# Rebalancing the expert-weight split over the attention steps, batching the per-quad scatter bookkeeping on GpSimd, issuing the region fills earlier and warming the Silu table

A Trainium2 kernel in raw Bass, reviewed for correctness before it was run.

## The reference

~~~python
import numpy as np
import jax
import jax.numpy as jnp
def _softmax(x, axis=-1):
    return jax.nn.softmax(x, axis=axis)
def _gelu(x):
    return jax.nn.gelu(x, approximate=True)
def _silu(x):
    return jax.nn.silu(x)
def _sigmoid(x):
    return jax.nn.sigmoid(x)
def _layernorm(x, axis=-1, eps=1e-05):
    m = jnp.mean(x, axis=axis, keepdims=True)
    v = jnp.var(x, axis=axis, keepdims=True)
    return (x - m) / jnp.sqrt(v + eps)
def _scatter_add(tgt, idx, src, axis=0):
    return tgt.at[idx].add(src)
def _segment_sum(src, seg, n):
    return jax.ops.segment_sum(src, seg, n)
kernel_name = 'mk_adj_ffn_d1_adj_r2_cf4da2'
def setup_inputs(seed: int=0):
    np.random.seed(seed)
    _w = jnp.asarray
    def _rec_inputs():
        import jax
        import jax.numpy as jnp
        _gk = jax.random.key(seed)
        x = -0.000929 + 1 * jax.random.normal(jax.random.fold_in(_gk, 1), (64, 128, 128), jnp.float32)
        _w = (1.0 + jnp.arange(128, dtype=jnp.float32)) ** (-0.5)
        _w = _w / _w.mean()
        _pij = jnp.clip(0.125 * _w[:, None] * _w[None, :], 0.0, 1.0)
        _a = jax.random.uniform(jax.random.fold_in(_gk, 2), (64, 128, 128)) < _pij
        _a = jnp.logical_or(_a, jnp.eye(128, dtype=bool))
        _af = _a.astype(jnp.float32)
        adj = _af
        return (x, adj)
    x, adj = _rec_inputs()
    def _L0_gnn_setup():
        import jax, jax.numpy as jnp
        import numpy as np
        B, N = (1, 2048)
        D_IN, D_OUT, H = (128, 128, 8)
        HD = D_OUT // H
        NEG = -9000000000000000.0
        def _xavier(key, shape):
            lim = np.sqrt(6.0 / (shape[0] + shape[1])).astype(np.float32)
            return jax.random.uniform(key, shape, jnp.float32, -lim, lim)
        key = jax.random.key(seed)
        ks = jax.random.split(key, 8)
        x = jax.random.normal(ks[0], (B, N, D_IN), jnp.float32)
        adj = (jax.random.uniform(ks[1], (B, N, N)) < 0.05).astype(jnp.float32)
        idx = jnp.arange(N)
        adj = adj.at[:, idx, idx].set(1.0)
        Wq = _xavier(ks[2], (D_IN, D_OUT))
        bq = jnp.zeros((D_OUT,), jnp.float32)
        Wk = _xavier(ks[3], (D_IN, D_OUT))
        bk = jnp.zeros((D_OUT,), jnp.float32)
        Wv = _xavier(ks[4], (D_IN, D_OUT))
        bv = jnp.zeros((D_OUT,), jnp.float32)
        Wo = _xavier(ks[5], (D_OUT, D_OUT))
        bo = jnp.zeros((D_OUT,), jnp.float32)
        return dict(x=x, adj=adj, Wq=Wq, bq=bq, Wk=Wk, bk=bk, Wv=Wv, bv=bv, Wo=Wo, bo=bo)
    _L0_gnn_all = _L0_gnn_setup()
    _L0_gnn_in = {k: v for k, v in _L0_gnn_all.items() if k in ('Wq', 'bq', 'Wk', 'bk', 'Wv', 'bv', 'Wo', 'bo')}
    del _L0_gnn_all
    def _L0_ffn_setup():
        import jax, jax.numpy as jnp
        import numpy as np
        D_MODEL = 128
        N_EXPERTS = 16
        HIDDEN = 256
        SCALE = 0.02
        key = jax.random.key(seed)
        ks = jax.random.split(key, 5)
        x = jax.random.normal(ks[0], (4, 4096, D_MODEL), dtype=jnp.float32)
        gate_w = jax.random.normal(ks[1], (D_MODEL, N_EXPERTS), dtype=jnp.float32) * SCALE
        gate_b = jnp.zeros((N_EXPERTS,), dtype=jnp.float32)
        w1 = jax.random.normal(ks[2], (N_EXPERTS, D_MODEL, HIDDEN), dtype=jnp.float32) * SCALE
        w2 = jax.random.normal(ks[3], (N_EXPERTS, D_MODEL, HIDDEN), dtype=jnp.float32) * SCALE
        w3 = jax.random.normal(ks[4], (N_EXPERTS, HIDDEN, D_MODEL), dtype=jnp.float32) * SCALE
        return {'x': x, 'gate_w': gate_w, 'gate_b': gate_b, 'w1': w1, 'w2': w2, 'w3': w3}
    _L0_ffn_all = _L0_ffn_setup()
    _L0_ffn_in = {k: v for k, v in _L0_ffn_all.items() if k in ('gate_w', 'gate_b', 'w1', 'w2', 'w3')}
    del _L0_ffn_all
    return {'x': x, 'adj': adj, 'L0_gnn_Wq': _L0_gnn_in['Wq'], 'L0_gnn_bq': _L0_gnn_in['bq'], 'L0_gnn_Wk': _L0_gnn_in['Wk'], 'L0_gnn_bk': _L0_gnn_in['bk'], 'L0_gnn_Wv': _L0_gnn_in['Wv'], 'L0_gnn_bv': _L0_gnn_in['bv'], 'L0_gnn_Wo': _L0_gnn_in['Wo'], 'L0_gnn_bo': _L0_gnn_in['bo'], 'L0_ffn_gate_w': _L0_ffn_in['gate_w'], 'L0_ffn_gate_b': _L0_ffn_in['gate_b'], 'L0_ffn_w1': _L0_ffn_in['w1'], 'L0_ffn_w2': _L0_ffn_in['w2'], 'L0_ffn_w3': _L0_ffn_in['w3']}
def reference(x, adj, L0_gnn_Wq, L0_gnn_bq, L0_gnn_Wk, L0_gnn_bk, L0_gnn_Wv, L0_gnn_bv, L0_gnn_Wo, L0_gnn_bo, L0_ffn_gate_w, L0_ffn_gate_b, L0_ffn_w1, L0_ffn_w2, L0_ffn_w3):
    import jax
    import jax.numpy as jnp
    def _L0_gnn_ref(x, adj, Wq, bq, Wk, bk, Wv, bv, Wo, bo):
        import jax, jax.numpy as jnp
        import numpy as np
        B, N = (1, 2048)
        D_IN, D_OUT, H = (128, 128, 8)
        HD = D_OUT // H
        NEG = -9000000000000000.0
        def _xavier(key, shape):
            lim = np.sqrt(6.0 / (shape[0] + shape[1])).astype(np.float32)
            return jax.random.uniform(key, shape, jnp.float32, -lim, lim)
        b, n, _ = x.shape
        def split_heads(t):
            return t.reshape(b, n, H, HD).transpose(0, 2, 1, 3)
        q = split_heads(x @ Wq + bq)
        k = split_heads(x @ Wk + bk)
        v = split_heads(x @ Wv + bv)
        scores = jnp.einsum('bhqd,bhkd->bhqk', q, k) / np.float32(np.sqrt(HD))
        scores = jnp.where(adj[:, None, :, :] > 0, scores, jnp.float32(NEG))
        attn = jax.nn.softmax(scores, axis=-1)
        out = jnp.einsum('bhqk,bhkd->bhqd', attn, v)
        out = out.transpose(0, 2, 1, 3).reshape(b, n, D_OUT)
        return out @ Wo + bo
    def _L0_ffn_ref(x, gate_w, gate_b, w1, w2, w3):
        import jax, jax.numpy as jnp
        import numpy as np
        D_MODEL = 128
        N_EXPERTS = 16
        HIDDEN = 256
        SCALE = 0.02
        n_experts = w1.shape[0]
        logits = jnp.einsum('bsd,de->bse', x, gate_w) + gate_b
        probs = jax.nn.softmax(logits, axis=-1)
        top_probs, top_idx = jax.lax.top_k(probs, 2)
        top_probs = top_probs / jnp.sum(top_probs, axis=-1, keepdims=True)
        dispatch = jnp.sum(jax.nn.one_hot(top_idx, n_experts, dtype=x.dtype) * top_probs[..., None], axis=-2)
        h1 = jnp.einsum('bsd,edh->bseh', x, w1)
        h2 = jnp.einsum('bsd,edh->bseh', x, w2)
        hidden = jax.nn.silu(h1) * h2
        expert_out = jnp.einsum('bseh,eho->bseo', hidden, w3)
        return jnp.einsum('bseo,bse->bso', expert_out, dispatch)
    x = x + _L0_gnn_ref(_layernorm(x, axis=-1), adj, L0_gnn_Wq, L0_gnn_bq, L0_gnn_Wk, L0_gnn_bk, L0_gnn_Wv, L0_gnn_bv, L0_gnn_Wo, L0_gnn_bo)
    x = x + _L0_ffn_ref(_layernorm(x, axis=-1), L0_ffn_gate_w, L0_ffn_gate_b, L0_ffn_w1, L0_ffn_w2, L0_ffn_w3)
    return x
_drawn_inputs = setup_inputs
def setup_inputs(seed=0):
    import zlib
    import numpy as np
    out = dict(_drawn_inputs(seed))
    spreads = {'L0_gnn_bq': (0.0, 0.295),
     'L0_gnn_bk': (0.0, 0.8),
     'L0_gnn_bv': (0.0, 0.1),
     'L0_gnn_bo': (0.0, 0.1),
     'L0_ffn_gate_b': (0.0, 0.8)}
    factors = {'L0_ffn_gate_w': 8.0, 'L0_ffn_w1': 8.0, 'L0_ffn_w2': 8.0, 'L0_ffn_w3': 8.0}
    for name, (base, spread) in spreads.items():
        noise = np.random.default_rng([zlib.crc32(name.encode()), seed]).standard_normal(out[name].shape)
        drawn = base * np.exp(spread * noise) if base else spread * noise
        out[name] = jnp.asarray(drawn.astype(out[name].dtype))
    for name, factor in factors.items():
        out[name] = (out[name] * factor).astype(out[name].dtype)
    return out
~~~

## The kernel before

This version passed the check below.

Parts that the change does not touch are left out, as marked.

~~~python
from contextlib import ExitStack
import concourse.bass as bass
from concourse import mybir
F32 = mybir.dt.float32
F32R = mybir.dt.float32r
BF16 = mybir.dt.bfloat16
I32 = mybir.dt.int32
U32 = mybir.dt.uint32
ALU = mybir.AluOpType
ACT = mybir.ActivationFunctionType
AX = mybir.AxisListType
P = 128
EPS = 1e-5
NEG = -9000000000000000.0
QUAD = 4
def static(v):
    return isinstance(v, int)
def wait(eng, sem, count):
    if not static(count) or count > 0:
        eng.wait_ge(sem, count)
def graph_attention_moe(nc, x, adj, wq, bq, wk, bk, wv, bv, wo, bo, gate_w, gate_b, w1, w2, w3, out):
    G, N, D = x.shape
    E, _, HID = w1.shape
    HEADS = 8
    HD = D // HEADS
    assert N == P and D == P and HID == 2 * P and HD == 16 and G % QUAD == 0
    QSCALE = float(HD) ** -0.5
    TOKENS = G * N
    TOPK = 2
    REGION = TOKENS + P
    ROW = D + 2
    NT_MAX = TOPK * TOKENS // P + E - 1
    RING = 16
    NT = -(-NT_MAX // RING) * RING
    FILL_ROW = E * REGION
    UP, DOWN = 2 * HID, 2 * D
    CHUNK = 4
    PAIRS = 8
    LAG = 4
    TILE_LOOP = RING + LAG
    NCHUNK = G // CHUNK
    X_FIRST = min(3 * CHUNK, G)
    STATS, APPLY, XT, QKV = 5, 4, 3, 2
    T_FIRST = -STATS
    T_LOOP = 14
    T_LOOP_END = T_LOOP + (G - STATS - T_LOOP) // QUAD * QUAD
    T_LAST = G - QUAD + 13
    assert T_LOOP_END > T_LOOP
    PIECE = 128
    PIECES = E * UP // PIECE
    SPLIT_FIRST = T_LAST + 1 - PIECES
    assert E * UP == G * N and UP == 2 * DOWN and X_FIRST - 2 <= SPLIT_FIRST < T_LOOP and T_LOOP_END <= T_LAST
    xs = nc.dram_tensor("slots", (E * REGION + P, ROW), F32, kind="Internal").ap()
    ys = nc.dram_tensor("expert_rows", (TOPK * TOKENS, D), F32, kind="Internal").ap()
    with ExitStack() as ctx:
        def sb(name, shape, dt=F32):
            return ctx.enter_context(nc.sbuf_tensor(name, shape, dt))
        def sem(name):
            return ctx.enter_context(nc.semaphore(name))
        bank = [ctx.enter_context(nc.psum_tensor(f"bank{i}", [P, 512], F32)) for i in range(8)]
        score_bank, pt_bank, misc_bank = bank[0:4], bank[4:6], bank[6:8]
        with ExitStack() as first_use:
            adj_all = first_use.enter_context(nc.sbuf_tensor("adj_all", [P, G * N], F32))
            w12_sb = first_use.enter_context(nc.sbuf_tensor("w12_sb", [P, E * UP], F32))
        w12_hi, w12_lo = sb("w12_hi", [P, E * UP], F32R), sb("w12_lo", [P, E * UP], F32R)
        w3_sb = sb("w3_sb", [P, E * DOWN])
        no_edge = sb("no_edge", [P, G * N], BF16)
        x_all = sb("x_all", [P, G * D])
# ... lines 69 to 151 left out
        def run_steps(eng, step):
            for t in range(T_FIRST, T_LOOP):
                step(t, t % QUAD)
            with eng.Fori(T_LOOP, T_LOOP_END - QUAD + 1, QUAD) as t:
                for k in range(QUAD):
                    step(t + k, (T_LOOP + k) % QUAD)
            for t in range(T_LOOP_END, T_LAST + 1):
                step(t, t % QUAD)
        def run_tiles(eng, tile_step):
            first, last = -2, NT + 3
            start = TILE_LOOP
            end = start + (NT - 2 - start) // RING * RING
            for t in range(first, start):
                tile_step(t, t % RING)
            with eng.Fori(start, end - RING + 1, RING) as t:
                for k in range(RING):
                    tile_step(t + k, (start + k) % RING)
            for t in range(end, last):
                tile_step(t, t % RING)
        def piece_of(t):
            i = t - SPLIT_FIRST
            if static(i):
                return slice(i * PIECE, (i + 1) * PIECE) if i >= 0 else None
            return bass.ds(i * PIECE, PIECE)
        SCATTER_STEPS = {3: (11, (0,)), 0: (12, (1,)), 1: (13, (2, 3)), 2: (0, ())}
        def quad_of(t, offset):
            if static(t):
                q = (t - offset) // QUAD
                return q if 0 <= q < G // QUAD else None
            return t
        def quad_count(t, offset, each=1):
            if static(t):
                return each * ((t - offset) // QUAD + 1)
            return (t - (offset - QUAD)) * each // QUAD if each % QUAD else (t - (offset - QUAD)) * (each // QUAD)
        block = ctx.enter_context(nc.Block())
        @block.sync
        def _(sp):
            x_v = x.rearrange("g n d -> n g d")
            adj_v = adj.rearrange("g n m -> n g m")
            xa = x_all[:, :].rearrange("p (g d) -> p g d", d=D)
            aa = adj_all[:, :].rearrange("p (g d) -> p g d", d=N)
            sp.dma_start(xa[:, 0:X_FIRST, :], x_v[:, 0:X_FIRST, :]).then_inc(s["x_first_loaded"], 16)
            for dst, src in ((wq_sb, wq), (wk_sb, wk), (wv_sb, wv), (wo_sb, wo), (gw_sb, gate_w)):
                sp.dma_start(dst[:, :], src).then_inc(s["small_loaded"], 16)
            for j, src in ((0, bq), (1, bk), (2, bv)):
                sp.dma_start(bqkv[:, j:j + 1], src.rearrange("(p a) -> p a", a=1)).then_inc(s["small_loaded"], 16)
            for dst, src in ((bo_bc, bo), (gb_bc, gate_b)):
                sp.dma_start(dst[:, :], src.rearrange("(a d) -> a d", a=1).to_broadcast([P, dst.shape[1]])
                             ).then_inc(s["small_loaded"], 16)
            sp.dma_start(aa[:, 0:X_FIRST, :], adj_v[:, 0:X_FIRST, :]).then_inc(s["adj_first_loaded"], 16)
            sp.dma_start(xa[:, X_FIRST:G, :], x_v[:, X_FIRST:G, :]).then_inc(s["x_rest_loaded"], 16)
            sp.dma_start(aa[:, X_FIRST:G, :], adj_v[:, X_FIRST:G, :]).then_inc(s["adj_rest_loaded"], 16)
            w12_v = w12_sb[:, :].rearrange("p (e n) -> p e n", e=E)
            sp.dma_start(w12_v[:, :, 0:HID], w1.rearrange("e d h -> d e h")).then_inc(s["experts_loaded"], 16)
            sp.dma_start(w12_v[:, :, HID:UP], w2.rearrange("e d h -> d e h")).then_inc(s["experts_loaded"], 16)
            w3_v = w3_sb[:, :].rearrange("p (e n) -> p e n", e=E)
            for c in range(2):
                sp.dma_start(w3_v[:, :, c * D:(c + 1) * D],
                             w3[:, c * P:(c + 1) * P, :].rearrange("e p o -> p e o")).then_inc(s["experts_loaded"], 16)
            sp.wait_ge(s["free_i_done"], 1)
            for e in range(E):
                first = sp.value_load(next_free_i[0:1, e:e + 1], min_val=e * REGION, max_val=e * REGION + TOKENS)
                sp.dma_start(xs[bass.ds(first, P), :], fill[:, :]).then_inc(s["regions_filled"], 16)
            sp.dma_start(xs[FILL_ROW:FILL_ROW + P, :], fill[:, :]).then_inc(s["regions_filled"], 16)
            for u in range(QUAD):
                sp.wait_ge(scattered[u], 16 * TOPK * (G // QUAD))
            sp.wait_ge(s["regions_filled"], 16 * (E + 1))
            sp.wait_ge(s["table_done"], 2)
            def load_tile(t, u, first_lap):
                if not first_lap:
                    wait_apart(sp, tile_scattered[u], t - u)
                row = sp.value_load(row_at[0:1, bass.ds(t, 1)], min_val=0, max_val=FILL_ROW)
                sp.dma_start(tile_in[:, u, :], xs[bass.ds(row, P), :]).then_inc(tile_loaded[u], 16)
            for t in range(RING):
                load_tile(t, t, True)
            with sp.Fori(RING, NT - RING + 1, RING) as t:
                for k in range(RING):
                    load_tile(t + k, k, False)
            for u in range(RING):
                sp.wait_ge(tile_scattered[u], 16 * (NT // RING))
            ys_v = ys[0:TOPK * TOKENS, :].rearrange("(c g p k) d -> c p g (k d)", g=CHUNK, p=P, k=TOPK)
            out_v = out.rearrange("(c g) n d -> c n g d", g=CHUNK)
            for c in range(min(PAIRS, NCHUNK)):
                sp.dma_start(pair_rows[:, c % PAIRS], ys_v[c]).then_inc(pair_loaded[c % PAIRS], 16)
            for c in range(NCHUNK):
                sp.wait_ge(s["out_done"], c + 1)
                if c + PAIRS < NCHUNK:
                    sp.dma_start(pair_rows[:, c % PAIRS], ys_v[c + PAIRS]).then_inc(pair_loaded[c % PAIRS], 16)
                sp.dma_start(out_v[c], xa[:, c * CHUNK:(c + 1) * CHUNK, :]).then_inc(s["sum_done"], 16)
            sp.wait_ge(s["sum_done"], 16 * NCHUNK)
        @block.gpsimd
        def _(pool):
# ... lines 244 to 259 left out
            g_.iota(dest[:, :, :], [[TOPK * P, QUAD], [1, TOPK]], base=0, channel_multiplier=TOPK,
                    allow_small_or_imprecise_dtypes=True).then_inc(s["const_zeroed"], 1)
            pool.wait_ge(s["const_zeroed"], 1)
            g_.affine_select(out=ident[:, :], in_=ident[:, :], compare_op=ALU.not_equal, fill=1.0, base=0,
                             pattern=[[-1, P]], channel_multiplier=1)
# ... lines 265 to 270 left out
            g_.affine_select(out=head_of[:, :], in_=head_of[:, :], compare_op=ALU.is_ge, fill=0.0, base=0,
                             pattern=[[-HD, HEADS]], channel_multiplier=1).then_inc(s["const_zeroed"], 1)
            pool.wait_ge(s["const_zeroed"], 2)
            g_.affine_select(out=head_of[:, :], in_=head_of[:, :], compare_op=ALU.is_ge, fill=0.0, base=HD - 1,
                             pattern=[[HD, HEADS]], channel_multiplier=-1).then_inc(s["const_made"], 1)
            pool.wait_ge(s["bias_done"], 1)
            def step(t, k):
                if live(t + STATS) or live(t - 2):
                    b = (k + 1) % 2
                    if live(t + STATS):
                        wait_apart(pool, s["mv1_done"], t + STATS + 1)
                    if live(t - 2):
                        wait_apart(pool, s["mv2_done"], t - 1)
                    g_.tensor_scalar(var_eps[:, b, :], mean_var[:, b, :, 1], EPS, None, ALU.add
                                     ).then_inc(s["eps_done"], 1)
                    wait_apart(pool, s["eps_done"], t - T_FIRST + 1)
                    g_.tensor_tensor(rstd[:, b, :], var_eps[:, b, :], neg_half[:, :], ALU.pow
                                     ).then_inc(s["rstd_done"], 1)
                g = t + XT
                if live(g):
                    pool.wait_ge(s["xn_done"], g + 1)
                    g_.tensor_tensor(cols(x_all, g), cols(x_all, g), bo_bc[:, :], ALU.add).then_inc(s["x_bo_done"], 1)
                offset, us = SCATTER_STEPS[k]
                if us and quad_of(t, offset) is not None:
                    if k == 3:
                        pool.wait_ge(s["gates_done"], quad_count(t, offset))
                        pool.wait_ge(s["slot_done"], quad_count(t, offset))
                    for u in us:
                        wait_apart(pool, scattered[u], quad_count(t, offset + QUAD, 16 * TOPK))
                        g = t - offset + u if static(t) else t + (u - offset)
                        g_.tensor_copy(rows[:, u, :, D], gates[:, u, :])
                        g_.tensor_copy(rows[:, u, :, D + 1].bitcast(I32), dest[:, u, :])
                        g_.tensor_copy(slot_out[:, u, :], slot[:, u, :]).then_inc(s["rows_made"], 1)
                        wait_apart(pool, s["rows_made"], g + 1)
                        g_.tensor_scalar(dest[:, u, :], dest[:, u, :], float(QUAD * P * TOPK), None, ALU.add
                                         ).then_inc(s["dest_done"], 1)
                        wait_apart(pool, s["row_data"], g + 1)
                        for c in range(TOPK):
                            g_.indirect_dma_start(
                                out=xs, out_offset=bass.IndirectOffsetOnAxis(ap=slot_out[:, u, c:c + 1], axis=0),
                                in_=rows[:, u, c, :], in_offset=None,
                                bounds_check=FILL_ROW - 1, oob_is_err=False).then_inc(scattered[u], 16)
                        wait_apart(pool, s["dest_done"], g + 1)
            run_steps(pool, step)
            def scatter_tile(t, u):
                wait_apart(pool, s["tile_out_done"], t + 1)
                g_.indirect_dma_start(
                    out=ys, out_offset=bass.IndirectOffsetOnAxis(ap=tile_in[:, u, D + 1:D + 2].bitcast(I32), axis=0),
                    in_=tile_out[:, u, :], in_offset=None,
                    bounds_check=TOPK * TOKENS - 1, oob_is_err=False).then_inc(tile_scattered[u], 16)
            with pool.Fori(0, NT - RING + 1, RING) as t:
                for u in range(RING):
                    scatter_tile(t + u, u)
        @block.vector
        def _(dve):
            v = nc.vector
            dve.wait_ge(s["const_made"], 1)
            v.memset(q_pairs[:, :, :, :], 0.0)
            v.tensor_reduce(parity[:, :], head_of[:, :].rearrange("p (j a) -> p a j", a=2), AX.X, ALU.add
                            ).then_inc(s["parity_done"], 1)
            v.tensor_scalar(neg_ident[:, :], ident[:, :], NEG, None, ALU.mult)
# ... lines 332 to 337 left out
            dve.wait_ge(s["bias_psum"], 1)
            v.tensor_tensor(bo_bc[:, :], misc_bank[0][:, 0:D], bo_bc[:, :], ALU.add).then_inc(s["bias_done"], 1)
            dve.wait_ge(s["x_first_loaded"], 16)
            def mark_absent(first, last):
                v.tensor_scalar(no_edge[:, first * N:last * N], adj_all[:, first * N:last * N], 0.0, None, ALU.is_le
                                ).then_inc(s["mask_done"], 1)
            def route_top2(t):
                wait_apart(dve, s["logit_done"], t - 4)
                for u in range(QUAD):
                    v.max(top_val[:, u, :], logits[:, u, :]).then_inc(s["top_val_done"], 1)
                for u in range(QUAD):
                    wait_apart(dve, s["top_val_done"], t - 8 + u + 1)
                    v.max_index(top_idx[:, u, :], top_val[:, u, :], logits[:, u, :]).then_inc(s["top_idx_done"], 1)
                v.tensor_tensor(gap[:, :], top_val[:, :, 1], top_val[:, :, 0], ALU.subtract).then_inc(s["gap_done"], 1)
            def route_onehot(t):
                dve.wait_ge(s["top_idx_done"], t - 5)
                v.tensor_copy(top_f[:, :].rearrange("p (u c) -> p u c", c=TOPK), top_idx[:, :, 0:TOPK]
                              ).then_inc(s["top_f_done"], 1)
                dve.wait_ge(s["top_f_done"], quad_count(t, 9))
                v.tensor_tensor(onehot[:, :, :, :].rearrange("p u c e -> p (u c) e"),
                                expert_iota[:, :].unsqueeze(1).to_broadcast([P, QUAD * TOPK, E]),
                                top_f[:, :].unsqueeze(2).to_broadcast([P, QUAD * TOPK, E]), ALU.is_equal
                                ).then_inc(s["onehot_done"], 1)
                dve.wait_ge(s["onehot_done"], quad_count(t, 9))
                v.tensor_tensor(chosen[:, :, :], onehot[:, :, 0, :], onehot[:, :, 1, :], ALU.add
                                ).then_inc(s["chosen_done"], 1)
            def route_slots(t, misc):
                q = quad_count(t, 10)
                rank = misc[:, 256:256 + (QUAD + 1) * E].rearrange("p (u e) -> p u e", e=E)
                dve.wait_ge(s["rank_psum"], q)
                wait(dve, s["free_done"], quad_count(t, 10 + QUAD))
                v.tensor_tensor(place[:, :, :], rank[:, 0:QUAD, :],
                                next_free[:, :].unsqueeze(1).to_broadcast([P, QUAD, E]), ALU.add
                                ).then_inc(s["place_done"], 1)
                dve.wait_ge(s["place_done"], q)
                v.tensor_tensor(next_free[:, :], rank[:, QUAD, :], next_free[:, :], ALU.add).then_inc(s["free_done"], 1)
                for c in range(TOPK):
                    hot = v.tensor_tensor(place_hot[:, :, c, :], onehot[:, :, c, :], place[:, :, :], ALU.mult)
                hot.then_inc(s["place_hot_done"], 1)
                dve.wait_ge(s["place_hot_done"], q)
                wait(dve, s["rows_made"], (q - 1) * QUAD if static(q) else t - 10)
                with nc.allow_low_precision(reason="whole numbers below 2^24, exact in float32 and int32"):
                    v.tensor_reduce(slot[:, :, :].rearrange("p u c -> p (u c)"),
                                    place_hot[:, :, :, :].rearrange("p u c e -> p (u c) e"), AX.X, ALU.add
                                    ).then_inc(s["slot_done"], 1)
                dve.wait_ge(s["gap_exp_done"], q)
                v.tensor_scalar(gap_den[:, :], gap_exp[:, :], 1.0, None, ALU.add).then_inc(s["gap_den_done"], 1)
                dve.wait_ge(s["gap_den_done"], q)
                v.reciprocal(gates[:, :, 0], gap_den[:, :]).then_inc(s["gate1_done"], 1)
                dve.wait_ge(s["gate1_done"], q)
                v.tensor_tensor(gates[:, :, 1], gates[:, :, 0], gap_exp[:, :], ALU.mult).then_inc(s["gates_done"], 1)
            def split_lo(t):
                piece = piece_of(t)
                dve.wait_ge(s["w12_hi_done"], t - SPLIT_FIRST + 1)
                v.tensor_tensor(w12_lo[:, piece], w12_sb[:, piece], w12_hi[:, piece].bitcast(F32), ALU.subtract
                                ).then_inc(s["w12_lo_done"], 1)
            def step(t, k):
                m0, m1 = misc_bank[k % 2], misc_bank[(k + 1) % 2]
# ... lines 396 to 403 left out
                def row_max(h):
                    dve.wait_ge(s["score_psum"], 2 * t + h + 1)
                    v.tensor_reduce(neg_max[:, k % 2, 4 * h:4 * h + 4],
                                    score_bank[2 * (k % 2) + h][:, :].rearrange("p (a n) -> p a n", a=4),
                                    AX.X, ALU.max, negate=True).then_inc(s["max_done"], 1)
                if live(t):
                    row_max(0)
# ... lines 411 to 432 left out
                if live(g):
                    dve.wait_ge(s["wo_psum"], g + 1)
                    dve.wait_ge(s["x_bo_done"], g + 1)
                    v.tensor_tensor(cols(x_all, g), m0[:, 0:D], cols(x_all, g), ALU.add).then_inc(s["x2_done"], 1)
                g = t + STATS
                if live(g):
# ... lines 439 to 450 left out
                if k == 0 and quad_of(t, 8) is not None:
                    if quad_of(t, 12) is not None:
                        dve.wait_ge(s["gap_exp_done"], quad_count(t, 12))
                    route_top2(t)
                if k == 1 and quad_of(t, 9) is not None:
                    route_onehot(t)
                g = t - 4
                if live(g):
# ... lines 459 to 462 left out
                    if k == 2 and quad_of(t, 10) is not None:
                        dve.wait_ge(s["rank_psum"], quad_count(t, 10))
                    v.tensor_tensor(logits[:, k, :], m1[:, P:P + E], gb_bc[:, :], ALU.add).then_inc(s["logit_done"], 1)
                g = t - 3
                if live(g):
# ... lines 468 to 477 left out
                    wait(dve, s["oT_psum"], g)
                    v.tensor_tensor(o_norm[:, :].rearrange("p (h d) -> p h d", h=HEADS), o_ps[:, :, 0:HD],
                                    recip_sum[:, :].unsqueeze(2).to_broadcast([P, HEADS, HD]), ALU.mult
                                    ).then_inc(s["o_done"], 1)
                g = t - 2
                if live(g):
                    b = (k + 1) % 2
                    dve.wait_ge(s["rstd_done"], t - T_FIRST + 1)
                    wait(dve, s["x2T_psum"], g - 3)
                    wait(dve, s["x2n_kept"], g - 3)
                    v.tensor_scalar(x2n[:, (k + 2) % 4, :], cols(x_all, g), mean_var[:, b, 1, 0:1], rstd[:, b, 1:2],
                                    ALU.subtract, ALU.mult).then_inc(s["x2n_done"], 1)
                if piece_of(t - 1) is not None:
                    split_lo(t - 1)
            run_steps(dve, step)
            split_lo(T_LAST)
            dve.wait_ge(s["free_done"], G // QUAD)
            v.tensor_copy(next_free_i[:, :], next_free[:, :]).then_inc(s["free_i_done"], 1)
            v.tensor_tensor(counts[:, :], next_free[:, :], region_base[:, :], ALU.subtract).then_inc(s["counts_done"], 1)
            dve.wait_ge(s["counts_psum"], 1)
            v.tensor_scalar(ntiles_a[:, :], misc_bank[0][0:E, 0:1], float(P - 1), None, ALU.add).then_inc(s["nt_a"], 1)
            dve.wait_ge(s["nt_a"], 1)
            v.tensor_scalar(ntiles_i[:, :], ntiles_a[:, :], P.bit_length() - 1, None, ALU.arith_shift_right
                            ).then_inc(s["nt_i"], 1)
            dve.wait_ge(s["nt_i"], 1)
            v.tensor_copy(ntiles[:, :], ntiles_i[:, :]).then_inc(s["nt_f"], 1)
            dve.wait_ge(s["nt_f"], 1)
            v.tensor_scalar(jump[:, :], ntiles[:, :], -float(P), float(REGION), ALU.mult, ALU.add
                            ).then_inc(s["jump_done"], 1)
            dve.wait_ge(s["upto_psum"], 1)
            v.tensor_copy(tiles_upto[:, :], misc_bank[1][0:E, 0:1]).then_inc(s["upto_done"], 1)
# ... lines 509 to 512 left out
            v.tensor_scalar(expert_f[:, :], misc_bank[0][0:1, 0:NT], float(E - 1), None, ALU.min)
            v.tensor_tensor(row_f[:, :], misc_bank[1][0:1, 0:NT], tile_row0[:, :], ALU.add).then_inc(s["table_f"], 1)
            dve.wait_ge(s["table_f"], 1)
            v.tensor_scalar(w_at[:, :], expert_f[:, :], float(DOWN), None, ALU.mult).then_inc(s["table_done"], 1)
            v.tensor_scalar(row_at[:, :], row_f[:, :], float(FILL_ROW), None, ALU.min).then_inc(s["table_done"], 1)
            def tile_step(t, k):
                g = t + 1
# ... lines 520 to 538 left out
            for c in range(NCHUNK):
                xc = x_all[:, c * CHUNK * D:(c + 1) * CHUNK * D].rearrange("p (g d) -> p g d", d=D)
                dve.wait_ge(pair_loaded[c % PAIRS], 16 * (c // PAIRS + 1))
                v.tensor_tensor(pair_sum[:, c % 2], pair_rows[:, c % PAIRS, :, 0:D], pair_rows[:, c % PAIRS, :, D:2 * D],
                                ALU.add).then_inc(s["table_f"], 1)
                dve.wait_ge(s["table_f"], c + 2)
                v.tensor_tensor(xc, xc, pair_sum[:, c % 2], ALU.add).then_inc(s["out_done"], 1)
        @block.scalar
        def _(act):
            a = nc.scalar
            act.wait_ge(s["const_dve"], 1)
            def step(t, k):
                m0, m1 = misc_bank[k % 2], misc_bank[(k + 1) % 2]
                def exps(h):
                    act.wait_ge(s["max_done"], 2 * t + h + 1)
                    wait(act, s["pt_psum"], 2 * (t - 2) + h + 1)
                    for i in range(4):
                        head = 4 * h + i
# ... lines 557 to 560 left out
                if live(g):
                    act.wait_ge(s["oT_psum"], g + 1)
                    a.copy(o_T[:, :], m1[:, 0:P]).then_inc(s["oT_done"], 1)
                if live(t):
                    exps(0)
                g = t - 1
                if live(g):
                    act.wait_ge(s["pt_psum"], 2 * g + 2)
                    wait(act, s["pv_psum"], 2 * (g - 1) + 2)
                    a.copy(probsT[:, 4:8, :], pt_bank[1][:, :].rearrange("p (h n) -> p h n", h=4)
                           ).then_inc(s["pt1_done"], 1)
                g = t + XT
                if live(g):
                    act.wait_ge(s["xT_psum"], g + 1)
                    wait(act, s["qkv_psum"], g - 1)
                    a.copy(xnT[:, (k + XT) % 2, :], m1[:, 0:P]).then_inc(s["xnT_done"], 1)
                if live(t):
                    exps(1)
                g = t - 3
                if live(g):
                    act.wait_ge(s["x2n_done"], g + 1)
                    a.copy(kept_at(g), x2n[:, (k + 1) % 4, :]).then_inc(s["x2n_kept"], 1)
                offset, us = SCATTER_STEPS[k]
                if us and quad_of(t, offset) is not None:
                    for u in us:
                        g = t - offset + u if static(t) else t + (u - offset)
                        act.wait_ge(s["x2n_kept"], g + 1)
                        if not static(g) or g >= QUAD:
                            act.wait_ge(scattered[u], quad_count(t, offset + QUAD, 16 * TOPK))
                        a.copy(rows[:, u, :, 0:D], kept_at(g).unsqueeze(1).to_broadcast([P, TOPK, D])
                               ).then_inc(s["row_data"], 1)
                if k == 1 and quad_of(t, 9) is not None:
                    q = quad_count(t, 9)
                    act.wait_ge(s["gap_done"], q)
                    wait(act, s["gates_done"], quad_count(t, 9 + QUAD))
                    a.activation(gap_exp[:, :], gap[:, :], ACT.Exp).then_inc(s["gap_exp_done"], 1)
                piece = piece_of(t)
                if piece is not None:
                    if static(t) and t == SPLIT_FIRST:
                        act.wait_ge(s["experts_loaded"], 16 * 4)
                        act.wait_ge(s["mask_done"], 2)
                    a.copy(w12_hi[:, piece], w12_sb[:, piece]).then_inc(s["w12_hi_done"], 1)
                g = t + QKV
                if live(g):
                    b = (k + QKV) % 2
                    act.wait_ge(s["qkv_psum"], g + 1)
                    wait(act, s["score_psum"], 2 * (g - 2) + 2)
                    for par in range(2):
                        a.activation(k_parity[:, b, par, :], m1[:, P:2 * P], ACT.Identity,
                                     bias=bk_parity[:, par:par + 1], scale=parity[:, par:par + 1])
                    a.activation(qT[:, b, :], m1[:, 0:P], ACT.Identity, bias=bq_scaled[:, :], scale=QSCALE)
                    wait(act, s["pv_psum"], 2 * (g - 4) + 2)
                    a.copy(v_aug[:, (k + QKV) % 4, :, 0:HD], m1[:, 2 * P:3 * P].rearrange("p (h d) -> p h d", h=HEADS)
                           ).then_inc(s["qkv_done"], 1)
            run_steps(act, step)
            def tile_step(t, k):
                g = t + 1
                if not static(g) or 0 <= g < NT:
                    b = (k + 1) % 2
                    act.wait_ge(s["tile_T_psum"], g + 1)
                    wait(act, s["gemm1_psum"], g - 1)
                    a.copy(tile_T_hi[:, b, :], bank[6 + b][:, 0:P]).then_inc(s["tile_T_hi_done"], 1)
                if not static(t) or 0 <= t < NT:
                    b = k % 2
                    act.wait_ge(s["gemm1_psum"], t + 1)
                    wait(act, s["hidden_done"], t - 1)
                    a.activation(silu[:, b, :], bank[b][:, 0:HID], ACT.Silu).then_inc(s["silu_done"], 1)
                g = t - 3
                if not static(g) or 0 <= g < NT:
                    u = (k - 3) % RING
                    act.wait_ge(s["gemm2_psum"], g + 1)
                    if not static(g) or g >= RING:
                        act.wait_ge(tile_scattered[u], g - u)
                    a.activation(tile_out[:, u, :], bank[4 + (k + 1) % 2][:, 0:D], ACT.Copy,
                                 scale=tile_in[:, u, D:D + 1]).then_inc(s["tile_out_done"], 1)
            run_tiles(act, tile_step)
        @block.tensor
        def _(pe):
            mm, tr = nc.tensor.matmul, nc.tensor.transpose
            pe.wait_ge(s["const_dve"], 1)
            mm(misc_bank[0][:, 0:D], bv_cols[:, :], wo_sb[:, :], start=True, stop=True).then_inc(s["bias_psum"], 1)
            pe.wait_ge(s["bias_done"], 1)
            def step(t, k):
                m0, m1 = misc_bank[k % 2], misc_bank[(k + 1) % 2]
                def scores(h):
                    wait(pe, s["exp_done"], 2 * (t - 2) + h + 1)
                    at = score_bank[2 * (k % 2) + h]
                    mm(at[:, :].rearrange("p (a n) -> p a n", a=4), neg_ident[:, :],
                       cols(no_edge, t).unsqueeze(1).to_broadcast([P, 4, P]), start=True, stop=False)
                    for j in range(2):
                        last = mm(at[:, 2 * j * P:2 * (j + 1) * P], q_pairs[:, k % 2, 2 * h + j, :],
                                  k_parity[:, k % 2, :, :].rearrange("p a n -> p (a n)"), start=False, stop=(j == 1))
                    last.then_inc(s["score_psum"], 1)
                def transpose_probs(h):
                    g = t - 1
                    pe.wait_ge(s["exp_done"], 2 * g + h + 1)
                    wait(pe, s["pt1_done" if h else "pt0_done"], g)
                    for i in range(4):
                        last = tr(pt_bank[h][:, i * P:(i + 1) * P], probs[:, (k + 1) % 2, 4 * h + i, :], ident[:, :])
                    last.then_inc(s["pt_psum"], 1)
                def weigh_values(h):
                    g = t - 1
                    pe.wait_ge(s["pt1_done" if h else "pt0_done"], g + 1)
                    for head in range(4 * h, 4 * h + 4):
                        last = mm(m0[:, head * (HD + 1):(head + 1) * (HD + 1)], probsT[:, head, :],
                                  v_aug[:, (k + 3) % 4, head, :], start=True, stop=True)
                    last.then_inc(s["pv_psum"], 1)
                if live(t):
                    pe.wait_ge(s["q_spread"], t + 1)
                    if static(t):
                        pe.wait_ge(s["mask_done"], 1 if t < X_FIRST else 2)
                    scores(0)
                g = t - 2
# ... lines 674 to 711 left out
                if k == 2 and quad_of(t, 10) is not None:
                    pe.wait_ge(s["chosen_done"], quad_count(t, 10))
                    for u in range(QUAD + 1):
                        at = m1[:, 256 + u * E:256 + (u + 1) * E]
# ... lines 716 to 727 left out
                if live(g):
# ... lines 729 to 732 left out
                    if k == 2 and quad_of(t, 10) is not None:
                        pe.wait_ge(s["free_done"], quad_count(t, 10))
                    mm(m1[:, 0:P], wq_sb[:, :], xnT[:, b, :], start=True, stop=True)
                    mm(m1[:, P:2 * P], wk_sb[:, :], xnT[:, b, :], start=True, stop=True)
# ... lines 737 to 742 left out
            pe.wait_ge(s["passed_done"], 1)
            pe.wait_ge(s["jump_done"], 1)
            mm(misc_bank[0][0:1, 0:NT], one[0:E, :], passed[:, :], start=True, stop=True)
            mm(misc_bank[1][0:1, 0:NT], jump[:, :], passed[:, :], start=True, stop=True).then_inc(s["table_psum"], 1)
            pe.wait_ge(s["table_done"], 2)
            pe.wait_ge(s["experts_loaded"], 16 * 4)
            column_regs = [pe.alloc_register(f"columns{i}") for i in range(LAG + RING)]
            def load_columns(t):
                count = min(LAG + RING, NT - (t - LAG)) if static(t) else LAG + RING
                at = slice(t - LAG, t - LAG + count) if static(t) else bass.ds(t - LAG, count)
                pe.load(column_regs[0:count], w_at[0:1, at])
            def columns(i):
                return pe.snap(column_regs[i], min_val=0, max_val=(E - 1) * DOWN)
            def due(g):
                return not static(g) or 0 <= g < NT
            pe.wait_ge(s["w12_lo_done"], PIECES)
            def tile_step(t, k):
                i = (k - TILE_LOOP) % RING + LAG
                if static(t) and t < TILE_LOOP:
                    i = t
                    if t == 0:
                        load_columns(LAG)
                elif i == LAG:
                    load_columns(t)
                if due(t):
                    b = k % 2
                    col = columns(i)
                    pe.wait_ge(s["tile_T_hi_done"], t + 1)
                    wait(pe, s["hidden_done"], t - 1)
                    mm(bank[b][:, :], tile_T_hi[:, b, :], w12_hi[:, bass.ds(2 * col, UP)],
                       start=True, stop=False)
                    mm(bank[b][:, :], tile_T_hi[:, b, :], w12_lo[:, bass.ds(2 * col, UP)],
                       start=False, stop=False)
                    pe.wait_ge(s["tile_T_lo_done"], t + 1)
# ... lines 777 to 802 left out
_INS = ["x", "adj", "L0_gnn_Wq", "L0_gnn_bq", "L0_gnn_Wk", "L0_gnn_bk", "L0_gnn_Wv", "L0_gnn_bv", "L0_gnn_Wo",
        "L0_gnn_bo", "L0_ffn_gate_w", "L0_ffn_gate_b", "L0_ffn_w1", "L0_ffn_w2", "L0_ffn_w3"]
def kernel(**inputs):
# ... lines 806 to 810 left out
    for name in _INS:
        a = np.ascontiguousarray(inputs[name])
        arrays[f"in_{name}"] = a
        args.append(nc.dram_tensor(f"in_{name}", a.shape, mybir.dt.from_np(a.dtype), kind="ExternalInput").ap())
    out = nc.dram_tensor("out", arrays["in_x"].shape, F32, kind="ExternalOutput").ap()
# ... lines 816 to 819 left out
~~~

## The change

The version shortens the hand-over from the attention steps to the expert tiles. The hi/lo split of the expert weights runs double-width pieces once the steady loop is over, so it ends several steps before the last one. GpSimd prepares gates, destinations and slots for a whole quad in one set of instructions instead of four. SP writes the spare fill block early and loads all sixteen region ends with one register load, and ScalarE runs a small Silu before the tile loop so that the table switch happens off the critical path.

~~~diff
--- before.py
+++ after.py
@@ -45,12 +45,13 @@
     T_LOOP = 14
     T_LOOP_END = T_LOOP + (G - STATS - T_LOOP) // QUAD * QUAD
     T_LAST = G - QUAD + 13
     assert T_LOOP_END > T_LOOP
-    PIECE = 128
-    PIECES = E * UP // PIECE
-    SPLIT_FIRST = T_LAST + 1 - PIECES
-    assert E * UP == G * N and UP == 2 * DOWN and X_FIRST - 2 <= SPLIT_FIRST < T_LOOP and T_LOOP_END <= T_LAST
+    PIECE = E * UP // 64
+    SPLIT_FIRST = X_FIRST - 2
+    SPLIT_STEPS = T_LOOP_END - SPLIT_FIRST + (E * UP - (T_LOOP_END - SPLIT_FIRST) * PIECE) // (2 * PIECE)
+    assert E * UP == G * N and UP == 2 * DOWN and SPLIT_FIRST < T_LOOP and SPLIT_FIRST + SPLIT_STEPS < T_LAST
+    assert (T_LOOP_END - SPLIT_FIRST) % 2 == 0
     xs = nc.dram_tensor("slots", (E * REGION + P, ROW), F32, kind="Internal").ap()
     ys = nc.dram_tensor("expert_rows", (TOPK * TOKENS, D), F32, kind="Internal").ap()
     with ExitStack() as ctx:
         def sb(name, shape, dt=F32):
@@ -169,11 +170,13 @@
             for t in range(end, last):
                 tile_step(t, t % RING)
         def piece_of(t):
             i = t - SPLIT_FIRST
-            if static(i):
-                return slice(i * PIECE, (i + 1) * PIECE) if i >= 0 else None
-            return bass.ds(i * PIECE, PIECE)
+            if not static(i):
+                return bass.ds(i * PIECE, PIECE)
+            late = max(t - T_LOOP_END, 0)
+            first = (i + late) * PIECE
+            return slice(first, first + (2 if t >= T_LOOP_END else 1) * PIECE) if 0 <= i < SPLIT_STEPS else None
         SCATTER_STEPS = {3: (11, (0,)), 0: (12, (1,)), 1: (13, (2, 3)), 2: (0, ())}
         def quad_of(t, offset):
             if static(t):
                 q = (t - offset) // QUAD
@@ -207,13 +210,16 @@
             w3_v = w3_sb[:, :].rearrange("p (e n) -> p e n", e=E)
             for c in range(2):
                 sp.dma_start(w3_v[:, :, c * D:(c + 1) * D],
                              w3[:, c * P:(c + 1) * P, :].rearrange("e p o -> p e o")).then_inc(s["experts_loaded"], 16)
+            sp.wait_ge(s["const_made"], 1)
+            sp.dma_start(xs[FILL_ROW:FILL_ROW + P, :], fill[:, :]).then_inc(s["regions_filled"], 16)
             sp.wait_ge(s["free_i_done"], 1)
+            behind = [sp.alloc_register(f"behind{e}") for e in range(E)]
+            sp.load(behind, next_free_i[0:1, 0:E])
             for e in range(E):
-                first = sp.value_load(next_free_i[0:1, e:e + 1], min_val=e * REGION, max_val=e * REGION + TOKENS)
+                first = sp.snap(behind[e], min_val=e * REGION, max_val=e * REGION + TOKENS)
                 sp.dma_start(xs[bass.ds(first, P), :], fill[:, :]).then_inc(s["regions_filled"], 16)
-            sp.dma_start(xs[FILL_ROW:FILL_ROW + P, :], fill[:, :]).then_inc(s["regions_filled"], 16)
             for u in range(QUAD):
                 sp.wait_ge(scattered[u], 16 * TOPK * (G // QUAD))
             sp.wait_ge(s["regions_filled"], 16 * (E + 1))
             sp.wait_ge(s["table_done"], 2)
@@ -290,28 +296,30 @@
                 if live(g):
                     pool.wait_ge(s["xn_done"], g + 1)
                     g_.tensor_tensor(cols(x_all, g), cols(x_all, g), bo_bc[:, :], ALU.add).then_inc(s["x_bo_done"], 1)
                 offset, us = SCATTER_STEPS[k]
+                if k == 3 and quad_of(t, offset) is not None:
+                    q = quad_count(t, offset)
+                    pool.wait_ge(s["gates_done"], q)
+                    pool.wait_ge(s["slot_done"], q)
+                    for u in range(QUAD):
+                        wait_apart(pool, scattered[u], quad_count(t, offset + QUAD, 16 * TOPK))
+                    wait_apart(pool, s["dest_done"], quad_count(t, offset + QUAD))
+                    g_.tensor_copy(rows[:, :, :, D], gates[:, :, :])
+                    g_.tensor_copy(rows[:, :, :, D + 1].bitcast(I32), dest[:, :, :])
+                    g_.tensor_copy(slot_out[:, :, :], slot[:, :, :]).then_inc(s["rows_made"], 1)
+                    wait_apart(pool, s["rows_made"], q)
+                    g_.tensor_scalar(dest[:, :, :], dest[:, :, :], float(QUAD * P * TOPK), None, ALU.add
+                                     ).then_inc(s["dest_done"], 1)
                 if us and quad_of(t, offset) is not None:
-                    if k == 3:
-                        pool.wait_ge(s["gates_done"], quad_count(t, offset))
-                        pool.wait_ge(s["slot_done"], quad_count(t, offset))
                     for u in us:
-                        wait_apart(pool, scattered[u], quad_count(t, offset + QUAD, 16 * TOPK))
                         g = t - offset + u if static(t) else t + (u - offset)
-                        g_.tensor_copy(rows[:, u, :, D], gates[:, u, :])
-                        g_.tensor_copy(rows[:, u, :, D + 1].bitcast(I32), dest[:, u, :])
-                        g_.tensor_copy(slot_out[:, u, :], slot[:, u, :]).then_inc(s["rows_made"], 1)
-                        wait_apart(pool, s["rows_made"], g + 1)
-                        g_.tensor_scalar(dest[:, u, :], dest[:, u, :], float(QUAD * P * TOPK), None, ALU.add
-                                         ).then_inc(s["dest_done"], 1)
                         wait_apart(pool, s["row_data"], g + 1)
                         for c in range(TOPK):
                             g_.indirect_dma_start(
                                 out=xs, out_offset=bass.IndirectOffsetOnAxis(ap=slot_out[:, u, c:c + 1], axis=0),
                                 in_=rows[:, u, c, :], in_offset=None,
                                 bounds_check=FILL_ROW - 1, oob_is_err=False).then_inc(scattered[u], 16)
-                        wait_apart(pool, s["dest_done"], g + 1)
             run_steps(pool, step)
             def scatter_tile(t, u):
                 wait_apart(pool, s["tile_out_done"], t + 1)
                 g_.indirect_dma_start(
@@ -374,9 +382,9 @@
                 for c in range(TOPK):
                     hot = v.tensor_tensor(place_hot[:, :, c, :], onehot[:, :, c, :], place[:, :, :], ALU.mult)
                 hot.then_inc(s["place_hot_done"], 1)
                 dve.wait_ge(s["place_hot_done"], q)
-                wait(dve, s["rows_made"], (q - 1) * QUAD if static(q) else t - 10)
+                wait(dve, s["rows_made"], quad_count(t, 10 + QUAD))
                 with nc.allow_low_precision(reason="whole numbers below 2^24, exact in float32 and int32"):
                     v.tensor_reduce(slot[:, :, :].rearrange("p u c -> p (u c)"),
                                     place_hot[:, :, :, :].rearrange("p u c e -> p (u c) e"), AX.X, ALU.add
                                     ).then_inc(s["slot_done"], 1)
@@ -489,9 +497,8 @@
                                     ALU.subtract, ALU.mult).then_inc(s["x2n_done"], 1)
                 if piece_of(t - 1) is not None:
                     split_lo(t - 1)
             run_steps(dve, step)
-            split_lo(T_LAST)
             dve.wait_ge(s["free_done"], G // QUAD)
             v.tensor_copy(next_free_i[:, :], next_free[:, :]).then_inc(s["free_i_done"], 1)
             v.tensor_tensor(counts[:, :], next_free[:, :], region_base[:, :], ALU.subtract).then_inc(s["counts_done"], 1)
             dve.wait_ge(s["counts_psum"], 1)
@@ -632,8 +639,10 @@
                     if not static(g) or g >= RING:
                         act.wait_ge(tile_scattered[u], g - u)
                     a.activation(tile_out[:, u, :], bank[4 + (k + 1) % 2][:, 0:D], ACT.Copy,
                                  scale=tile_in[:, u, D:D + 1]).then_inc(s["tile_out_done"], 1)
+            act.wait_ge(s["gates_done"], G // QUAD)
+            a.activation(gap_exp[:, :], gap[:, :], ACT.Silu)
             run_tiles(act, tile_step)
         @block.tensor
         def _(pe):
             mm, tr = nc.tensor.matmul, nc.tensor.transpose
@@ -754,9 +763,9 @@
             def columns(i):
                 return pe.snap(column_regs[i], min_val=0, max_val=(E - 1) * DOWN)
             def due(g):
                 return not static(g) or 0 <= g < NT
-            pe.wait_ge(s["w12_lo_done"], PIECES)
+            pe.wait_ge(s["w12_lo_done"], SPLIT_STEPS)
             def tile_step(t, k):
                 i = (k - TILE_LOOP) % RING + LAG
                 if static(t) and t < TILE_LOOP:
                     i = t
~~~

## The check

The check is the build for the chip, then a run in the instruction-level simulator with its race detector on. The run must end, and the outputs must be finite and agree with the reference within bounds. The ways it can end:

A. it passes
B. a data race: two accesses to the same memory (SBUF, PSUM or DRAM) that nothing orders, a PSUM bank conflict among them
C. a semaphore race: a wait that different increments can meet, or an increment or clear that is not ordered with a wait and can change what the wait sees
D. deadlock or hang: instructions wait on each other for ever, whether the build finds the cycle, the simulator stops, or the run times out
E. NaN or inf turns up in an output or on the way
F. wrong values: finite, but they differ from the reference by more than the check allows
G. a read of memory that was never written or still holds another tile's data, or an access out of bounds
H. the build refuses the kernel: no space, an operand or instruction that the hardware rules do not allow, or a check of the builder such as low-precision accumulation
I. the chip stops the program with an error

## The review, before the run

**Weight split, coverage.** With G=64, `T_LOOP_END` is 14 + 45//4*4 = 58 and `T_LAST` is 73. `PIECE` is 8192//64 = 128, `SPLIT_FIRST` is 10, and `SPLIT_STEPS` is 48 + 2048//256 = 56. Both assertions hold: 66 < 73, and 48 is even.

Steps 10..57 write pieces 0..47. Step 58 has i=48, late=0 and covers columns 6144..6400. Step 59 has i=49, late=1 and starts at 50*128 = 6400. Step 65 has i=55, late=7 and covers 62*128..64*128 = 8192. There is no gap or overlap.

**Weight split, ordering.** VectorE calls `split_lo(t - 1)` for t = 11..66, which is 56 calls. Step 58 is static and asks for `piece_of(57)`, where `t >= T_LOOP_END` is false. The width is therefore 128, as ScalarE wrote it inside its loop.

The wait `t - SPLIT_FIRST + 1` still counts one increment per step. TensorE waits for `SPLIT_STEPS` = 56, the exact total. Dropping `split_lo(T_LAST)` is right because `piece_of(66)` is already None. The guard on `mask_done` and `experts_loaded` still fires at static t = 10, so reuse of the `adj_all` space is ordered as before.

**GpSimd batch, buffers.** `rows[:, :, :, D]`, `D + 1` and `slot_out` are now overwritten for all four u at k = 3. Their readers are the previous quad's indirect DMAs. The loop waits on every `scattered[u]` for `quad_count(t, offset + QUAD, 16 * TOPK)`: 0 at t=11, 32 at t=15, 384 at t=59. Each u gets two DMAs of 16 per quad, so this is the full earlier count.

The later DMAs for u = 1..3 follow `wait_apart(pool, s["rows_made"], q)` on the same queue, and still wait for `row_data`. ScalarE writes columns 0:D only, disjoint from the GpSimd columns. That overlap in time existed before in the same strided form.

**GpSimd batch, counts.** `rows_made` now rises by 1 per quad. VectorE waits for `quad_count(t, 10 + QUAD)`: 0 at t=10 (skipped), (14-10)//4 = 1 at t=14, and 15 at t=70. That is q-1 every time, so `slot` and `gates` are not rewritten before GpSimd has copied them.

`dest_done` also rises by 1 per quad, and the next quad waits for q-1 before it reads `dest`. The +1024 add itself waits for `rows_made` q. The iota layout of `dest` already spans all u, so the batched add gives the same values.

**Deadlock.** GpSimd waits at t=15 for DMAs that it issued itself at t=13. They need nothing further from any engine. `gates_done` and `slot_done` come from VectorE step t-1, as before.

**SP.** `regions_filled` still receives 17 × 16 and is awaited only at 16*(E+1). The spare block at `FILL_ROW` lies outside the scatters' `bounds_check=FILL_ROW - 1`. `sp.load(behind, ...)` into 16 registers followed by `snap` follows the form TensorE uses with 20 registers. `next_free_i` is ordered by `free_i_done`.

**Silu warm-up.** It overwrites `gap_exp` after `gates_done` reaches 16, and the instruction carrying that increment is the last reader of `gap_exp`. The last write of `gap` (t=68) was awaited through `gap_done` at t=69. Nothing reads the result.

**Numerics.** The arithmetic is unchanged: the same split subtraction, the same gates, and integers far below 2^24.

**Least trusted place.** The early `fill` DMA relies on `sp.wait_ge(s["const_made"], 1)`, and the lines that write `fill` are not shown. If GpSimd writes it among its constants, it precedes the instruction that raises `const_made`, since that block ends there. VectorE already relies on the same signal for `ident`, whose shown write carries no increment of its own. A `fill` written by VectorE would be exposed. Register pressure on SP is a smaller doubt.

Chances: A 91%, B 3%, C 1%, D 1%, E 0.5%, F 1%, G 1%, H 1.5%, I 0%.

Forecast: A

## The result

The version passed the check.

## An earlier try

An earlier version of this change failed with a data race:

~~~text
RaceCondition: Single-core race (core 0)
WRITE(gap_exp) without proper synchronization with prior op READ(gap_exp) which is DVE instruction #1538, but this WRITE is only synchronized with DVE instructions through #1527.
Prior Instruction I-3090 : DVE TensorTensor wait:S[gate1_done]>=16 out=[dt.float32@gates_set+1:[[8, 128], [2, 4]]] in=[dt.float32@gates_set:[[8, 128], [2, 4]], dt.float32@gap_exp_set:[[4, 128], [1, 4]]] op=AluOpType.mult  update:S[gates_done]++1
Current Instruction I-4611 : ACT Activation out=[dt.float32@gap_exp_set:[[4, 128], [1, 4]]] in=[dt.float32@gap_set:[[4, 128], [1, 4]], 0, 1, 0] func=ActivationFunctionType.Silu 
~~~

From that version to this one:

~~~diff
--- before.py
+++ after.py
@@ -634,18 +634,19 @@
                     a.activation(silu[:, b, :], bank[b][:, 0:HID], ACT.Silu).then_inc(s["silu_done"], 1)
                 g = t - 3
                 if not static(g) or 0 <= g < NT:
                     u = (k - 3) % RING
                     act.wait_ge(s["gemm2_psum"], g + 1)
                     if not static(g) or g >= RING:
                         act.wait_ge(tile_scattered[u], g - u)
                     a.activation(tile_out[:, u, :], bank[4 + (k + 1) % 2][:, 0:D], ACT.Copy,
                                  scale=tile_in[:, u, D:D + 1]).then_inc(s["tile_out_done"], 1)
+            act.wait_ge(s["gates_done"], G // QUAD)
             a.activation(gap_exp[:, :], gap[:, :], ACT.Silu)
             run_tiles(act, tile_step)
         @block.tensor
         def _(pe):
             mm, tr = nc.tensor.matmul, nc.tensor.transpose
             pe.wait_ge(s["const_dve"], 1)
             mm(misc_bank[0][:, 0:D], bv_cols[:, :], wo_sb[:, :], start=True, stop=True).then_inc(s["bias_psum"], 1)
             pe.wait_ge(s["bias_done"], 1)
             def step(t, k):
~~~

## Which parts matter

Each of these was run through the same check:

- the change without its part at lines 173 to 215 (from `if static(i):`) of the kernel before: read memory that it had not written, or went out of bounds ("RuntimeError: Attempt to read data for sbuf tensor w12_lo (id: 9) accessed memory that's potentially conflicting with /   - w12_sb (line 65, ")
- the change without its part at lines 294 to 306 (from `if us and quad_of(t, offset) is not None:`) of the kernel before: failed with a data race ("RaceCondition: Single-core race (core 0) / WRITE(slot) without proper synchronization with prior op READ(slot) which is Pool instruction #97, but this WRITE is only synchronized with Pool instructions through #93. / Prior Instruction I-1071 :  PL TensorCopy out=[dt.int32@slot_out_set+4:[[8, 128], [1, 2]]] in=[dt.int32@slot_set+4:[[8, 128], [1, 2]]]  update:S[rows_made]++1")
- the change without its part at lines 313 to 378 (from `wait_apart(pool, s["dest_done"], g + 1)`) of the kernel before: deadlocked ("DeadlockException: Deadlock detected! / simulate(): machine quiescent with 5 timeline(s) still parked — deadlock: /   core 0 I-1056: parked on SemWait { wait: SyncWait { sync_type: semaphore, id: 162, ant_name: Some("dest_done"), wait_mode: sem_ge_imm, wait_value: Some(2), wait_reg: None }, receive_overhead_ns: 8 }")

## Why

The riskiest places are decided by the earlier try and by the three runs with a part left out. In each of those runs one side of a changed count or range was kept without its partner.

**Silu warm-up.** The instruction overwrites `gap_exp`, whose last reader is the multiply that produces `gates[:, :, 1]`. ScalarE's per-quad wait for `gates_done` asks only for `quad_count(t, 9 + QUAD)`, which is 15 at the last quad's step, t = 69.

That covers the first 15 quads. The 16th multiply, the one with `wait:S[gate1_done]>=16` in the race report, comes after it. The earlier try had no further wait and raced there. `act.wait_ge(s["gates_done"], G // QUAD)` closes it, because that multiply itself raises `gates_done` to 16.

**Weight split.** `first_use` gives back `adj_all` and `w12_sb` before `w12_hi` and `w12_lo` are allocated. The tool text shows `w12_lo` sharing memory with `w12_sb`. A column of `w12_lo` that is not yet split therefore still belongs to another tensor.

The new `piece_of` covers 48 pieces of 128 columns at steps 10..57 and 8 pieces of 256 at steps 58..65. That is 8192 columns in 56 increments, and TensorE waits for `SPLIT_STEPS` = 56.

With the old `piece_of` kept, 64 single pieces are needed up to step 73. VectorE splits at most up to step 72, since `split_lo(T_LAST)` is gone, so the last 128 columns of `w12_lo` are never written. TensorE's wait for 56 increments does not catch that. That run ended in the read of `w12_lo` that conflicts with `w12_sb`. The message does not name the column. TensorE also waits for `table_done`, which VectorE raises after its last step, so the other 63 pieces are split before the tile loop and the code points to the piece never written. The left-out part also held SP's fill changes, but the old SP code still makes 17 increments, so it does not explain this failure.

**`rows_made`.** GpSimd now copies `slot` for four u at once and increments once per quad. VectorE's `wait(dve, s["rows_made"], quad_count(t, 10 + QUAD))` asks for q-1 before it rewrites `slot`.

With the four copies per quad kept and the new wait in place, four increments come where one is counted. A count of q-1 is then met before all of quad q-1 is copied. The run gave a race between the write of `slot` and a GpSimd copy of it.

**`dest_done`.** The trailing `wait_apart(pool, s["dest_done"], g + 1)` had to go. With it kept, the wait for u = 1 of the first quad asks for 2. The first increment comes at step 11, this wait stands at step 12, and the second increment stands at step 15 in the same queue. GpSimd waits for an instruction behind itself, and the run parked on `dest_done` with value 2. The left-out part also held VectorE's new `rows_made` wait. The old one asks for 4 at t = 14, when only one increment can have come, so by the code it would block too; that was not run alone.

The replacement, `wait_apart(pool, s["dest_done"], quad_count(t, offset + QUAD))`, asks for q-1 before the next quad reads `dest`, which only earlier instructions supply.

**Row buffers.** The last two columns of `rows`, and `slot_out`, are rewritten for all u at k = 3. The wait on every `scattered[u]` asks for 0 at t = 11 and 32 at t = 15, the full count of the previous quad's two DMAs. Dropping that wait for u = 1..3 could leave their DMAs in flight during the rewrite. Not run.

**Not settled.** No run isolates the early fill DMA, the sixteen-register load or the added `scattered[u]` waits. They passed only as part of the whole.

## On a chip

A pass says nothing about whether the Silu warm-up saves time. The Trainium skill, in "ScalarE activation tables: per-element evaluation and per-set limits", says that the compiler back end places the table loads per block, so where the load lands on a chip is not shown by the code.

## The review in hindsight

The forecast was right. The step that decided the Silu place was "the instruction carrying that increment is the last reader of `gap_exp`", and the earlier try shows that this wait is exactly what was needed. The counts "`rows_made` now rises by 1 per quad" and "q-1 every time" are what the race with a part left out confirms. The `w12_lo` failure shows what happens when the pieces that VectorE splits do not cover all 8192 columns.

There is one omission. The review speaks only of "reuse of the `adj_all` space". It does not say that `w12_lo` takes memory of `w12_sb`, although `first_use` and the assertion `E * UP == G * N` point to shared space. So it treated coverage as a matter of gaps and overlaps, without saying that an unsplit column would be a read of another tensor's data.

The place named as least trusted, the early `fill` DMA, caused no failure, and no run tested it alone.

## What to carry to other kernels

When several increments are merged into one, find every wait on that semaphore, on the engine itself as well as on others. A wait too low for the increments that were made gave a race here, and one too high deadlocked an engine on its own later instruction. When the pieces of a job change size, check the covered range and the final wait together, above all where the destination shares memory with another tensor. A throwaway warm-up instruction still writes its output, so check its order against every reader and writer of that buffer, in the last trip too.
